# A change to a kernel

A Trainium2 kernel in raw Bass. Each change is traced through the code before it is run; then its result is given, and at the end why.

## The inputs

From the reference program:

~~~python
kernel_name = 'mk_decoder_postln_d1_seqx_r4_d24b9d'
~~~

The reference program's inputs, by name, type and shape:

~~~text
x: float32 [4, 1024, 256]
ctx_768: float32 [4, 77, 192]
L0_attn_g: float32 [256]
L0_attn_w_qkv: float32 [3072, 256]
L0_attn_w_out: float32 [256, 1024]
L0_attn_pm: float32 [2, 16, 16, 64]
L0_xattn_Wq: float32 [256, 256]
L0_xattn_bq: float32 [256]
L0_xattn_Wk: float32 [192, 256]
L0_xattn_bk: float32 [256]
L0_xattn_Wv: float32 [192, 256]
L0_xattn_bv: float32 [256]
L0_xattn_Wo: float32 [256, 256]
L0_xattn_bo: float32 [256]
L0_ffn_gate_w: float32 [8, 256]
L0_ffn_w_gate: float32 [8, 256, 352]
L0_ffn_w_up: float32 [8, 256, 352]
L0_ffn_w_down: float32 [8, 352, 256]
L0_ffn_sw_gate: float32 [256, 352]
L0_ffn_sw_up: float32 [256, 352]
L0_ffn_sw_down: float32 [352, 256]
L0_ffn_shared_gate_w: float32 [1, 256]
~~~

## The kernel

This version passes the check below. Parts that the changes do not touch are left out, as marked.

~~~python
from contextlib import ExitStack
import concourse.bass as bass
from concourse import mybir
F32 = mybir.dt.float32
BF16 = mybir.dt.bfloat16
F16 = mybir.dt.float16
I32 = mybir.dt.int32
ALU = mybir.AluOpType
ACT = mybir.ActivationFunctionType
AX = mybir.AxisListType
P = 128
D = 256
KD = D // P
H, DH = 16, 64
SEG, MEM = 128, 16
NK = SEG + MEM
HX, DX = 16, 16
NCTX, CCTX = 77, 192
E, I = 9, 352
NE = 8
IT = [(0, 128), (128, 128), (256, 96)]
ROPE_HALF = DH // 2
SCALE = DH ** -0.5
XSCALE = DX ** -0.5
CLAMP = 10000.0
RMS_EPS = 1.1920929e-07
LN_EPS = 1e-5
TT = 512
NB = TT // P
FLAT = (HX // 2) * NCTX
NCH = -(-FLAT // P)
OG = (HX // 2) * (DX + 1)
IP = 384
BB = 8
NQ = 2 * BB + NE - 1
CONTEXT = "ck . cv . cb .".split()
# ... lines 37 to 52 stand in the diff
        if q < NQ:
            pieces += [([("turn", q + 1)] if q + 1 < NQ else []) + [("both", q)]]
        pieces += [([("load", q + 3)] if q + 3 < NQ else []) + ([("flip", q - 1)] if 0 < q <= NQ else [])
                   + ([("back", q - 2)] if q >= 2 else [])]
    pieces[-1] += [("gather", t) for t in range(GATHERS)]
    return pieces
def combine_steps():
    pieces = []
    for t in range(BB):
        pieces += [[("add", t)] + ([("gather", t + GATHERS)] if t + GATHERS < BB else [])]
        if t % NB == NB - 1:
            pieces += [[("fs", t // NB)], [("fr", t // NB)], [("fn", t // NB)]]
    return pieces
M_USE, M_N = {}, 0
_shared = shared_steps()
_order = [step for mark in LAST_ROUTER for step in ([("rank",)] if mark == "kp" else _shared.pop(0) if mark == "+" else [])]
for _step in _order + sum(routed_steps(), []):
    if _step[0] in ("up", "down", "rank", "turn", "both", "flip", "back"):
        M_USE[_step] = M_N
        M_N += 2 if _step[0] in ("up", "both") else 1
CHUNKS = [0, 2, 1, 3, 4, 5]
MAGIC = float(0x5F3759DF)
PASSES = [(0, 0), (0, 1), (1, 0)]
W_SCALE, X_SCALE, H_SCALE = 64.0, 64.0, 32.0
class Ring:
    def __init__(self, sem, name, slots):
        self.slots = slots
        self.filled = [sem(f"{name}_filled{s}") for s in range(slots)]
        self.drained = [sem(f"{name}_drained{s}") for s in range(slots)]
    def full(self, base, k):
        return self.filled[k % self.slots], base + (k // self.slots + 1)
    def free(self, base, k):
        return self.drained[k % self.slots], base + (k // self.slots + 1)
    def done(self, base, k):
        return self.drained[k % self.slots], base + (k // self.slots + 2)
    def credit(self, eng):
        for s in self.drained:
            eng.sem_inc(s, 1)
# ... lines 91 to 100 left out
def rsqrt_steps(dve, chain, out, var, eps, tmp_a, tmp_b):
    chain.then(dve.tensor_scalar(tmp_a, var, eps, None, ALU.add))
    chain.then(dve.tensor_scalar(tmp_b.bitcast(I32), tmp_a.bitcast(I32), 1, None, ALU.logical_shift_right))
    chain.then(dve.tensor_scalar(out.bitcast(I32), tmp_b.bitcast(I32), -1.0, MAGIC, ALU.mult, ALU.add))
# ... lines 105 to 108 left out
def bcast(ap, axis, n):
    shape = list(ap.shape)
    return ap.unsqueeze(axis).broadcast_to(shape[:axis] + [n] + shape[axis:])
# ... lines 112 to 120 left out
def self_attention(nc, dram, keep, y_dram):
# ... lines 122 to 124 left out
    with ExitStack() as ctx:
        def sb(name, shape, dt=F32):
            return ctx.enter_context(nc.sbuf_tensor(name, shape, dt))
# ... lines 128 to 219 left out
        def _(sp):
            for ring in (rt, rq, rs, ro):
                ring.credit(sp)
            for s in (s_roped, s_store[0], s_store[1]):
                sp.sem_inc(s, 1)
# ... lines 225 to 233 left out
            def load(r, at):
                sp.dma_start(x[:, r, :], x_d[bass.ds(at, SEG), :]).then_inc(x_in[r], 16)
                sp.dma_start(rope[:, r, :, :], rope_d[bass.ds(at, SEG), :, :]).then_inc(x_in[r], 16)
            def reload(sg):
                sp.wait_ge(*rt.done(sg.t, sg.tu["x", 1]))
                sp.sem_inc(s_pace, 1)
                sp.wait_ge(s_rope, sg.n + 1)
                sp.sem_inc(s_pace, 1)
                load(sg.nxt, sg.n * SEG + 2 * SEG)
            def reload_residual(sg):
                sp.wait_ge(s_store[sg.cur], sg.turn * 16 + 17)
                sp.sem_inc(s_pace, 1)
                sp.dma_start(xr[:, sg.cur, :], x_d[bass.ds(sg.s * SEG + 2 * SEG, SEG), :]).then_inc(xr_in[sg.cur], 16)
# ... lines 247 to 249 left out
            def store(sg):
                sp.wait_ge(*rq.done(sg.q, sg.qu["y", 1]))
                sp.sem_inc(s_pace, 1)
                sp.dma_start(y_dram[bass.ds(sg.s * SEG, SEG), :], y[:, sg.cur, :]).then_inc(s_store[sg.cur], 16)
# ... lines 254 to 273 left out
        def _(pool):
            pool.memset(kz[:, :, :, :, 0:SEG], 0.0).then_inc(s_static, 1)
            pool.memset(v[:, :, :, DH:DH + 1], 1.0).then_inc(s_static, 1)
            def program(sg):
                for kind, k in sg.steps:
# ... lines 279 to 285 left out
                    if kind == "s" and k % 4 == 3:
                        for p in range(k - 3, k + 1):
                            pool.wait_ge(*rs.done(sg.sc, p))
                        pool.sem_inc(s_step, 1)
# ... lines 290 to 375 left out
        def _(dve):
# ... lines 377 to 400 left out
            def program(sg):
                cur, nxt, n = sg.cur, sg.nxt, sg.n
                for kind, k in sg.steps:
                    use = sg.tu.get((kind, k))
                    if kind == "x" and k == 0:
                        dve.wait_ge(x_in[nxt], sg.nturn * 32 + 32)
                        dve.tensor_copy(rms_seg[:, nxt:nxt + 1], rstd[:, bass.ds(n, 1)])
                        dve.tensor_scalar(rope_r[:, nxt, :, :], rope[:, nxt, :, :], rstd[:, bass.ds(n, 1)], None, ALU.mult).then_inc(s_rope, 1)
# ... lines 409 to 526 left out
def cross_attention_and_experts(nc, dram, keep, y_dram, out):
    batches = dram["ctx_t"].shape[0]
    tiles = dram["x"].shape[0] // TT // batches
    ident = keep["ident"]
    with ExitStack() as ctx:
        def sb(name, shape, dt=F32):
            return ctx.enter_context(nc.sbuf_tensor(name, shape, dt))
# ... lines 534 to 556 left out
        y1 = sb("y1", [P, 2, NB, D])
        SIL = 3
        def norm_buffers(name):
            return [sb(f"{name}_{part}", shape) for part, shape in (
                ("stats", [P, NB, 6]), ("mean_var", [P, NB, 2]), ("rstd", [P, NB]), ("tmp_a", [P, NB]), ("tmp_b", [P, NB]))]
        ln_attend, ln_final = norm_buffers("ln"), norm_buffers("ln_final")
        x1T = sb("x1_transposed", [P, KD, TT])
        oxT = x1T
        qT = sb("xq_transposed", [P, KD, TT])
        sc = sb("x_scores", [P, 2, KD, NCH * P])
        mx = sb("x_max", [P, 2, HX])
        pT = sb("x_probs_transposed", [P, 2, KD * NCH, P])
        rc = sb("x_recip", [P, HX])
        ox = sb("x_heads", [P, NB, D])
        x2 = sb("x2", [P, BB, D])
        x2T = x1T
        x2s = sb("x2_transposed_split", [P, 2, 2, KD, TT], F16)
        lg = sb("logits", [P, NB, E])
        top = sb("top", [P, 4, NB])
        ex = sb("expert_exp", [P, NB, NE])
        r8 = sb("router_tmp", [P, 4, NB, NE])
        gate = sb("shared_gate", [P, BB])
        sel = sb("chosen", [P, 2, BB, NE])
        wt = sb("choice_weights", [P, 2, BB])
        cum = sb("chosen_before", [P, BB + 1, NE])
        both_sel = sb("chosen_either", [P, BB, NE])
        lower = sb("rank_lower", [P, P])
        ones = sb("ones", [P, P])
        tiles_i = sb("expert_tiles_int", [P, 2, NE], I32)
        run = sb("expert_tiles_running", [P, 2, 2 * NE])
        place = sb("place", [P, BB, NE])
        place_of = sb("place_times_choice", [P, BB, NE])
        place2 = sb("place_chosen", [P, 2, BB])
        idx = sb("pair_place", [P, 2, BB], I32)
        qnum = sb("tile_number", [P, NQ])
        qcmp = sb("tile_past_expert", [P, NQ, NE])
        qexp = sb("tile_expert_f", [P, NQ])
        texp = sb("tile_expert", [P, NQ], I32)
        wt_u = sb("choice_weights_used", [P, 2, BB])
        sil = sb("silu_gate", [P, SIL, TT])
        hS32 = sb("hidden_shared", [P, len(IT), TT])
        hS = hS32[:, :, :].bitcast(F16).rearrange("p n (z t) -> p n z t", z=2)
        hQ = sb("hidden_routed", [P, 2, 2, IP], F16)
        xin = sb("pairs_in", [P, 3, D])
        xq = sb("pairs_transposed_split", [P, 2, 2, KD, P], F16)
        eo = sb("pairs_out", [P, 2, D])
        gath = sb("pairs_gathered", [P, 2, 2, D])
        gathered = [gath[:, 0], gath[:, 1], xin[:, 0:2], eo]
        acc = sb("acc", [P, BB, D])
        fin = sb("out_tile", [P, NB, D])
        pairs_dram = nc.dram_tensor("tokens_by_expert", [NQ * P, D], F32, kind="Internal").ap()
        values_dram = nc.dram_tensor("values_by_expert", [NQ * P, D], F32, kind="Internal").ap()
        ps_t = ctx.enter_context(nc.psum_tensor("ps2_t", [P, 2, 512], F32))
        ps_q = ctx.enter_context(nc.psum_tensor("ps2_q", [P, 2, 512], F32))
        ps_m = ctx.enter_context(nc.psum_tensor("ps2_m", [P, 4, 512], F32))
        T_FIRST = {"tx": 0, "a0": 2, "a1": 5, "a2": 8, "a3": 11, "to": 14, "t2": 16}
        T_N = 18
        Q_K, Q_V, Q_VB, Q_PREP = 0, 1, 2, 6
        Q_FIRST, Q_N = {}, 0
        for step in LAYER + ROUTER:
            if step in ("q", "o", "r") or step[0] in "sw":
                Q_FIRST[step] = Q_N
                Q_N += Q_COST[step[0]]
        RANK = M_USE["rank",]
        H_N = len(IT) * tiles + NQ
        rt = Ring(sem, "x_transpose", 2)
        rq = Ring(sem, "x_project", 2)
        rm = Ring(sem, "x_matrix", 4)
        T_TURNS, Q_TURNS, M_TURNS = T_N * tiles // 2, (Q_PREP + Q_N * tiles) // 2, M_N // 4
        s_w = sem("x_weights_loaded")
        s_ffn = [sem(f"expert_loaded{e}") for e in range(E)]
        s_ctx = sem("ctx_loaded")
        s_static = sem("x_static_ready")
        s_y1 = [sem("y1_loaded0"), sem("y1_loaded1")]
        s_kbd = sem("ctx_k_blocks_ready")
        s_chain = sem("attention_chain")
# ... lines 633 to 642 left out
        s_fin = sem("out_ready")
# ... lines 644 to 646 left out
        s_pace = sem("waited")
        s_epace = sem("tile_expert_waited")
        s_adopt = sem("batch_adopted")
# ... lines 650 to 659 left out
        LN_STEPS = 2 * NB + RSQRT_STEPS
        ROUTER_STEPS = 20
        CHAIN = 2 * LN_STEPS + ROUTER_STEPS
        PLACE_STEPS = 1 + BB + 15
        CHAIN_B = CHAIN * tiles + PLACE_STEPS
        FINAL_B = BB + 2 * LN_STEPS
        block = ctx.enter_context(nc.Block())
        class Tile:
            def __init__(self, i, off, j):
                self.i, self.off, self.j = i, off, j
                self.blocks = self.before(NB)
                self.ip, self.it, self.tQ = self.batches(Q_TURNS), self.before(T_N // 2), Q_PREP + Q_N * j
                self.chain = self.batches(CHAIN_B) + j * CHAIN
                self.im = self.batches(M_TURNS)
            def batches(self, per):
                return self.i * per + self.off * per
            def before(self, per):
                return self.i * (per * tiles) + (self.off * tiles + self.j) * per
            def rows(self):
                return bass.ds(self.before(TT), TT)
        class Stage:
# ... lines 681 to 688 left out
            def steps(self):
                f = self.experts
                pieces = [([("cut", e)], None) for e in range(E)] if self.first else []
                if f:
                    pieces = [([], f)] * LATER + [(piece, f) for piece in routed_steps()]
# ... lines 694 to 698 left out
                for step, a in work:
# ... lines 700 to 703 left out
                    while given < len(pieces) and (given < dot if self.first else given * dots < dot * len(pieces)):
                        yield from ((piece, pieces[given][1]) for piece in pieces[given][0])
                        given += 1
                for piece, of in pieces[given:]:
                    yield from ((step, of) for step in piece)
                combine, shared = combine_steps() if f else [], shared_steps()
                if self.tiles:
                    for step in LAST_ROUTER:
                        if step == "scatter":
                            yield ("scatter",), self.tiles[0]
# ... lines 714 to 722 left out
        def each_stage(eng, program):
            program(Stage(0, 0, None, True, first=True))
            with eng.Fori(0, batches - 2) as i:
                program(Stage(i, 1, 0, True))
            program(Stage(batches - 2, 1, 0, False))
            program(Stage(batches - 1, None, 0, False))
        def per_slot(f, n, slots, per=16):
            each = len(range(n % slots, NQ, slots))
            return f.batches(per * each) + per * (n // slots + 1)
        small = [(wq[:, :, :], dram["xWq"].rearrange("(k p) n -> p k n", p=P)),
                 (wk[:, 0, :], dram["xWk"][0:P, :]), (wk[0:CCTX - P, 1, :], dram["xWk"][P:CCTX, :]),
                 (wv[:, 0, :], dram["xWv"][0:P, :]), (wv[0:CCTX - P, 1, :], dram["xWv"][P:CCTX, :]),
                 (wo[:, :, :], dram["xWo"].rearrange("(k p) n -> p k n", p=P)),
                 (bq[:, :], dram["xbq"]), (bk[:, :], dram["xbk"]),
                 (bv[:, :], dram["xbv"].partition_broadcast(NCTX)), (bo[:, :], dram["xbo"].partition_broadcast(P)),
                 (spread[:, :], dram["spread"]), (maskv[:, :, :], dram["maskv"]), (maskk[:, :], dram["maskk"]),
                 (rev[:, :], dram["rev"]), (lower[:, :], dram["lower"]), (qnum[:, :], dram["qnum"]), (gw[:, :, :], dram["router"].rearrange("(k p) e -> p k e", p=P))]
        def staging(e):
            flat = hS32[:, :, :].rearrange("p n t -> p (n t)") if e % 2 else acc[:, 0:6, :].rearrange("p t d -> p (t d)")
            gate, up = (flat[:, w * KD * IP:(w + 1) * KD * IP].rearrange("p (k i) -> p k i", k=KD) for w in range(2))
            return gate, up, (xin if e % 2 else fin)[:, 0:len(IT), :]
        def staged(e):
            gate, up, down = staging(e)
            return [(gate, lambda d: d["w_gate"][e].rearrange("(k p) m -> p k m", p=P)),
                    (up, lambda d: d["w_up"][e].rearrange("(k p) m -> p k m", p=P)),
                    (down[:, 0:2, :], lambda d: d["w_down"][e, 0:2 * P, :].rearrange("(n p) d -> p n d", p=P)),
                    (down[0:I - 2 * P, 2, :], lambda d: d["w_down"][e, 2 * P:I, :])]
        def splits(e):
            gate, up, down = staging(e)
            last = I - 2 * P
            return [(gate, wg[:, :, :, e, :]), (up, wu[:, :, :, e, :]), (down[:, 0:2, :], wd[:, :, e, 0:2, :]),
                    (down[0:last, 2:3, :], wd[0:last, :, e, 2:3, :])]
        @block.sync
        def _(sp):
            for ring in (rt, rq, rm):
                ring.credit(sp)
            for s in (s_x1, s_x2, s_exp, s_out, s_val[0], s_val[1]):
                sp.sem_inc(s, 1)
            sp.sem_inc(s_x2lo, KD)
            sp.sem_inc(s_hlo, SIL)
            def load(a):
                if a.j == 0:
                    ctx_t = dram["ctx_t"][bass.ds(a.batches(1), 1), :, :].rearrange("b c k -> (b c) k")
                    sp.dma_start(ctxT[:, 0, :], ctx_t[0:P, :]).then_inc(s_ctx, 16)
                    sp.dma_start(ctxT[0:CCTX - P, 1, :], ctx_t[P:CCTX, :]).then_inc(s_ctx, 16)
                sp.dma_start(y1[:, a.j, :, :], y_dram[a.rows(), :].rearrange("(t p) d -> p t d", p=P)).then_inc(s_y1[a.j], 16)
            for dst, src in small[:4]:
                sp.dma_start(dst, src).then_inc(s_w, 16)
            load(Tile(0, 0, 0))
            for dst, src in small[4:]:
                sp.dma_start(dst, src).then_inc(s_w, 16)
            sp.wait_ge(s_static, 6)
            sp.dma_start(pairs_dram.rearrange("(t p) d -> p t d", p=P), bcast(gath[:, 0, 0, :], 1, NQ)).then_inc(s_zero, 16)
            def program(stage):
                if stage.first:
                    for e in range(E):
                        if e >= 2:
                            sp.wait_ge(s_wlo, e - 1)
                        for dst, part in staged(e):
                            sp.dma_start(dst, part(dram)).then_inc(s_ffn[e], 16)
                for step, a in stage.steps():
                    if step == "n1s" and stage.following(a):
                        sp.wait_ge(s_x2, a.blocks + 1)
                        load(stage.following(a))
                    elif step[0] == "load":
                        q = step[1]
                        if q == 0:
                            sp.wait_ge(s_scat, a.batches(16 * 2 * BB) + 16 * 2 * BB)
                        if q >= 3:
                            sp.wait_ge(*rm.full(a.batches(M_TURNS), M_USE["turn", q - 3]))
                        sp.dma_start(xin[:, q % 3, :], pairs_dram[q * P:(q + 1) * P, :]).then_inc(s_xin[q % 3], 16)
                    elif step[0] == "back":
                        q = step[1]
                        sp.wait_ge(*rm.done(a.batches(M_TURNS), M_USE[step]))
                        sp.dma_start(values_dram[q * P:(q + 1) * P, :], eo[:, q % 2, :]).then_inc(s_val[q % 2], 16)
                    elif step[0] == "fn":
                        h = step[1]
                        sp.wait_ge(s_fin, a.batches(BB) + (h + 1) * NB)
                        sp.dma_start(out[bass.ds(a.batches(BB * P) + h * NB * P, NB * P), :].rearrange("(t p) d -> p t d", p=P),
                                     fin[:, :, :]).then_inc(s_out, 16)
            each_stage(sp, program)
            sp.wait_ge(s_out, 16 * tiles * batches + 1)
        @block.gpsimd
        def _(pool):
            pool.memset(va[:, :, DX:DX + 1], 1.0).then_inc(s_static, 1)
            pool.memset(sc[:, :, :, FLAT:NCH * P], 0.0).then_inc(s_static, 1)
            pool.memset(ones[:, :], 1.0).then_inc(s_static, 1)
            pool.memset(cum[:, 0, :], 0.0).then_inc(s_static, 1)
            pool.memset(run[:, :, 0:NE], 0.0).then_inc(s_static, 1)
            pool.memset(gath[:, 0, 0, :], 0.0).then_inc(s_static, 1)
            pool.wait_ge(s_w, 16 * len(small))
            def program(stage):
                for step, a in stage.steps():
                    if step == "tx":
                        pool.wait_ge(*rt.full(a.it, T_FIRST["tx"] + 1))
                        for t in range(NB):
                            pool.tensor_tensor(y1[:, a.j, t, :], y1[:, a.j, t, :], bo[:, :], ALU.add).then_inc(s_x1b, 1)
                    elif step[0] == "s" and a:
                        t = int(step[1])
                        pool.wait_ge(s_max, a.blocks + (t + 1))
                        x = sc[:, t % 2, :, 0:FLAT].rearrange("p g (h k) -> p g h k", k=NCTX)
                        pool.tensor_tensor(x, x, bcast(mx[:, t % 2, :].rearrange("p (g h) -> p g h", g=KD), 3, NCTX),
                                           ALU.subtract).then_inc(s_sub, 1)
                    elif step == "t2":
                        for k in range(KD):
                            pool.wait_ge(*rt.done(a.it, T_FIRST["t2"] + k))
                            pool.tensor_tensor(x2s[:, a.j, 1, k, :], x2T[:, k, :], x2s[:, a.j, 0, k, :],
                                               ALU.subtract).then_inc(s_x2lo, 1)
                    elif step[0] == "scatter":
                        pool.wait_ge(s_zero, 16)
                        pool.wait_ge(s_adopt, a.batches(1) + 1)
                        pool.wait_ge(s_x2, a.batches(BB) + BB + 1)
                        pool.sem_inc(s_pace, 1)
                        for t in range(BB):
                            for z in range(2):
                                pool.indirect_dma_start(pairs_dram, bass.IndirectOffsetOnAxis(ap=idx[:, z, t:t + 1], axis=0),
                                                        x2[:, t, :], None).then_inc(s_scat, 16)
                    elif step[0] == "gather":
                        t = step[1]
                        if t == 0:
                            for n in range(2):
                                last = max(range(n, NQ, 2))
                                pool.wait_ge(s_val[n], per_slot(a, last, 2) + 1)
                        if t >= GATHERS:
                            pool.wait_ge(s_add, a.batches(BB) + (t - GATHERS + 1))
                        pool.sem_inc(s_pace, 1)
                        for z in range(2):
                            pool.indirect_dma_start(gathered[t % GATHERS][:, z, :], None, values_dram,
                                                    bass.IndirectOffsetOnAxis(ap=idx[:, z, t:t + 1], axis=0)
                                                    ).then_inc(s_gath[t % GATHERS], 16)
            each_stage(pool, program)
        @block.tensor
        def _(pe):
            pe.wait_ge(s_w, 16 * len(small))
            pe.wait_ge(s_static, 6)
            rows = [P, CCTX - P]
            def program(stage):
                expert = {}
                def turn(src, use, ready):
                    for k in range(KD):
                        pe.wait_ge(*rt.free(a.it, use + k))
                        for t in range(NB):
                            if k == 0:
                                pe.wait_ge(*ready(t))
                            ins = pe.transpose(ps_t[:, (use + k) % 2, t * P:(t + 1) * P],
                                               src[:, t, k * P:(k + 1) * P], ident[:, :])
                        ins.then_inc(rt.filled[(use + k) % 2], 1)
                def turned(use):
                    for k in range(KD):
                        pe.wait_ge(*rt.done(a.it, use + k))
                def context_keys():
                    pe.wait_ge(s_ctx, a.batches(32) + 32)
                    pe.wait_ge(*rq.free(a.ip, Q_K))
                    for g in range(KD):
                        for k in range(2):
                            ins = pe.matmul(ps_q[:, 0, g * NCTX:(g + 1) * NCTX], wk[0:rows[k], k, g * P:(g + 1) * P],
                                            ctxT[0:rows[k], k, :], start=(k == 0), stop=(k == 1))
                    ins.then_inc(rq.filled[0], 1)
                def context_values():
                    pe.wait_ge(*rq.free(a.ip, Q_V))
                    for k in range(2):
                        ins = pe.matmul(ps_q[0:NCTX, 1, 0:D], ctxT[0:rows[k], k, :], wv[0:rows[k], k, :],
                                        start=(k == 0), stop=(k == 1))
                    ins.then_inc(rq.filled[1], 1)
                def value_blocks():
                    pe.wait_ge(*rq.done(a.ip, Q_V))
# ... lines 889 to 904 left out
                def scores(t):
                    if t == 0:
                        for g in range(KD):
                            pe.wait_ge(*rq.done(a.ip, a.tQ + Q_FIRST["q"] + g))
                        pe.wait_ge(s_kbd, a.batches(KD) + KD)
# ... lines 910 to 948 left out
                def router():
                    turned(T_FIRST["t2"])
                    use = a.tQ + Q_FIRST["r"]
                    pe.wait_ge(*rq.free(a.ip, use))
                    for t in range(NB):
# ... lines 954 to 957 left out
                def rank():
                    pe.wait_ge(s_chain, a.batches(CHAIN_B) + (CHAIN * tiles + 1 + BB))
                    pe.wait_ge(*rm.free(a.im, RANK))
                    before, count = ps_m[:, RANK % 4, 0:BB * NE], ps_m[:, RANK % 4, BB * NE:(BB + 1) * NE]
                    pe.matmul(before, lower[:, :], both_sel[:, :, :], start=True, stop=False)
                    pe.matmul(before, ones[:, :], cum[:, 0:BB, :], start=False, stop=True)
                    pe.matmul(count, ones[:, :], cum[:, BB, :], start=True, stop=True).then_inc(rm.filled[RANK % 4], 1)
                def shared_up(j, n):
                    if n == 0:
                        pe.wait_ge(s_wlo, E)
                        pe.wait_ge(s_x2lo, a.batches(KD * tiles) + KD * (j + 2))
                    m0, m = IT[n]
                    for w, mat in enumerate((wg, wu)):
                        use = M_USE["up", j, n] + w
                        pe.wait_ge(*rm.free(a.im, use))
                        for k in range(KD):
                            for p, (zw, zx) in enumerate(PASSES):
                                ins = pe.matmul(ps_m[0:m, use % 4, :], mat[:, zw, k, NE, m0:m0 + m], x2s[:, j, zx, k, :],
                                                start=(k == 0 and p == 0), stop=(k == KD - 1 and p == 2))
                        ins.then_inc(rm.filled[use % 4], 1)
                def shared_down(j, u):
                    if u == 0:
                        pe.wait_ge(s_hlo, a.batches(len(IT) * tiles) + (len(IT) * (j + 1) + SIL))
                    use = M_USE["down", j, u]
                    pe.wait_ge(*rm.free(a.im, use))
                    for t in (2 * u, 2 * u + 1):
                        for n, (m0, m) in enumerate(IT):
                            for p, (zh, zw) in enumerate(PASSES):
                                ins = pe.matmul(ps_m[:, use % 4, (t % 2) * D:(t % 2 + 1) * D],
                                                hS[0:m, n, zh, t * P:(t + 1) * P], wd[0:m, zw, NE, n, :],
                                                start=(n == 0 and p == 0), stop=(n == len(IT) - 1 and p == 2))
                    ins.then_inc(rm.filled[use % 4], 1)
                def turn_pairs(q):
                    use = M_USE["turn", q]
                    pe.wait_ge(s_xin[q % 3], per_slot(a, q, 3))
                    pe.wait_ge(*rm.free(a.im, use))
                    for k in range(KD):
                        ins = pe.transpose(ps_m[:, use % 4, k * P:(k + 1) * P], xin[:, q % 3, k * P:(k + 1) * P], ident[:, :])
                    ins.then_inc(rm.filled[use % 4], 1)
                def routed_up(q):
                    if q == 0:
                        pe.wait_ge(s_adopt, a.batches(1) + 1)
                        pe.sem_inc(s_epace, 1)
                    expert[q] = pe.value_load(texp[0:1, q:q + 1], min_val=0, max_val=(NE - 1) * IP)
                    pe.wait_ge(*rm.done(a.im, M_USE["turn", q]))
                    for w, mat in enumerate((wg, wu)):
                        use = M_USE["both", q] + w
                        pe.wait_ge(*rm.free(a.im, use))
                        for k in range(KD):
                            for p, (zw, zx) in enumerate(PASSES):
                                w_e = mat[:, zw, k, :, :].rearrange("p e m -> p (e m)")[:, bass.ds(expert[q], IP)]
                                ins = pe.matmul(ps_m[:, use % 4, 0:IP], xq[:, q % 2, zx, k, :], w_e,
                                                start=(k == 0 and p == 0), stop=(k == KD - 1 and p == 2))
                        ins.then_inc(rm.filled[use % 4], 1)
                def flip(q):
                    use = M_USE["flip", q]
                    pe.wait_ge(*rm.done(a.im, M_USE["both", q] + 1))
                    pe.wait_ge(*rm.free(a.im, use))
                    for n in range(len(IT)):
                        part = slice(n * P, (n + 1) * P)
                        ins = pe.transpose(ps_m[:, use % 4, part], sil[:, (len(IT) * tiles + q) % SIL, part], ident[:, :])
                    ins.then_inc(rm.filled[use % 4], 1)
                def routed_down(q):
                    pe.wait_ge(*rm.done(a.im, M_USE["flip", q]))
                    use = M_USE["back", q]
                    pe.wait_ge(*rm.free(a.im, use))
                    for n, (m0, m) in enumerate(IT):
                        for p, (zh, zw) in enumerate(PASSES):
                            w_t = wd[0:m, zw, :, :, :].rearrange("p e n d -> p (e n d)")[:, bass.ds(expert[q] * (len(IT) * D // IP) + n * D, D)]
                            ins = pe.matmul(ps_m[:, use % 4, 0:D], hQ[0:m, q % 2, zh, n * P:(n + 1) * P], w_t,
                                            start=(n == 0 and p == 0), stop=(n == len(IT) - 1 and p == 2))
                    ins.then_inc(rm.filled[use % 4], 1)
                    expert.pop(q)
                for step, a in stage.steps():
                    if step == "ck":
                        context_keys()
                    elif step == "cv":
                        context_values()
# ... lines 1036 to 1051 left out
                    elif step == "t2":
                        turn(x2[:, NB * a.j:NB * a.j + NB, :], T_FIRST["t2"], lambda t: (s_x2, a.blocks + (t + 2)))
                    elif step == "r":
                        router()
                    elif step == "kp":
                        rank()
                    elif step[0] == "up":
                        shared_up(*step[1:])
                    elif step[0] == "down":
# ... lines 1061 to 1071 left out
        def _(dve):
            def norm_stats(buffers, chain, src):
                st, ag = buffers[:2]
                for t in range(NB):
# ... lines 1076 to 1078 left out
                dve.sem_inc(s_step, 1)
                for t in range(NB):
# ... lines 1081 to 1086 left out
            def norm_scale(buffers, src, dst, signal):
                _, ag, rstd, _, _ = buffers
                for t in range(NB):
# ... lines 1090 to 1093 left out
            def program(stage):
                chain, final = Chain(s_chain, dve), Chain(s_final, dve)
# ... lines 1096 to 1152 left out
                def chosen(z):
                    return sel[:, z, NB * a.j:NB * a.j + NB, :]
                def first_of(k, vals, m):
                    chain.then(dve.tensor_reduce(m, vals, AX.X, ALU.max))
                    chain.then(dve.tensor_tensor(eq, vals, bcast(m, 2, NE), ALU.is_equal))
                    chain.then(dve.tensor_tensor(eq, eq, bcast(rev[:, :], 1, NB), ALU.mult))
                    chain.then(dve.tensor_reduce(pick, eq, AX.X, ALU.max))
                    chain.then(dve.tensor_tensor(k, eq, bcast(pick, 2, NE), ALU.is_equal))
                def router_shift():
                    use = a.tQ + Q_FIRST["r"]
                    dve.wait_ge(*rq.full(a.ip, use))
                    dve.tensor_scalar(lg[:, :, :], ps_q[:, use % 2, 0:NB * E].rearrange("p (t e) -> p t e", t=NB),
# ... lines 1165 to 1170 left out
                    first_of(chosen(1), e2, m2)
                def router_weights():
                    blocks = slice(NB * a.j, NB * a.j + NB)
                    chain.then(dve.tensor_tensor(tmp, m1, m2, ALU.add))
                    chain.then(dve.tensor_scalar(tmp, tmp, W_SCALE * H_SCALE, None, ALU.mult))
                    chain.then(dve.reciprocal(tmp, tmp))
                    chain.then(dve.tensor_tensor(wt[:, 0, blocks], m1, tmp, ALU.mult))
                    chain.then(dve.tensor_tensor(wt[:, 1, blocks], m2, tmp, ALU.mult))
                    chain.then(dve.tensor_scalar(gate[:, blocks], gate[:, blocks], 1.0, W_SCALE * H_SCALE, ALU.add, ALU.mult))
                    chain.then(dve.reciprocal(gate[:, blocks], gate[:, blocks]))
                    assert chain.at == CHAIN, chain.at
                def count_before():
                    chain.start(a.batches(CHAIN_B) + tiles * CHAIN)
                    chain.then(dve.tensor_tensor(both_sel[:, :, :], sel[:, 0], sel[:, 1], ALU.add))
                    for t in range(BB):
                        chain.then(dve.tensor_tensor(cum[:, t + 1, :], cum[:, t, :], both_sel[:, t, :], ALU.add))
                def find_places():
                    dve.wait_ge(*rm.full(a.im, RANK))
                    chain.then(dve.tensor_scalar(tiles_i[:, 0, :], ps_m[:, RANK % 4, BB * NE:(BB + 1) * NE], P - 1.0, None, ALU.add))
                    chain.then(dve.tensor_scalar(tiles_i[:, 1, :], tiles_i[:, 0, :], 7, None, ALU.logical_shift_right))
                    chain.then(dve.tensor_copy(run[:, 0, NE:], tiles_i[:, 1, :]))
                    for n, far in enumerate((1, 2, 4)):
                        src, dst = run[:, n % 2], run[:, (n + 1) % 2]
                        chain.then(dve.tensor_tensor(dst[:, NE:], src[:, NE:], src[:, NE - far:2 * NE - far], ALU.add))
                    upto = run[:, 1]
                    dve.scalar_tensor_tensor(out=place[:, :, :], in0=bcast(upto[:, NE - 1:2 * NE - 1], 1, BB), scalar=float(P),
                                             in1=ps_m[:, RANK % 4, 0:BB * NE].rearrange("p (t e) -> p t e", t=BB),
                                             op0=ALU.mult, op1=ALU.add).then_inc(rm.drained[RANK % 4], 1)
                    dve.wait_ge(*rm.done(a.im, RANK))
                    for z in range(2):
                        chain.then(dve.tensor_tensor(place_of[:, :, :], place[:, :, :], sel[:, z], ALU.mult))
                        chain.then(dve.tensor_reduce(place2[:, z, :], place_of[:, :, :], AX.X, ALU.add))
                    chain.then(dve.tensor_copy(idx[:, :, :], place2[:, :, :]))
                    chain.then(dve.tensor_tensor(qcmp[:, :, :], bcast(qnum[:, :], 2, NE), bcast(upto[:, NE:], 1, NQ), ALU.is_ge))
                    chain.then(dve.tensor_reduce(qexp[:, :], qcmp[:, :, :], AX.X, ALU.add))
                    chain.then(dve.tensor_scalar(qexp[:, :], qexp[:, :], NE - 1.0, float(IP), ALU.min, ALU.mult))
                    chain.then(dve.tensor_copy(texp[:, :], qexp[:, :]))
                    dve.tensor_copy(wt_u[:, :, :], wt[:, :, :]).then_inc(s_adopt, 1)
                    assert chain.at == PLACE_STEPS, chain.at
                def times_up(k, use, cols):
                    dve.wait_ge(*rm.done(a.im, use))
                    dve.wait_ge(*rm.full(a.im, use + 1))
                    h = sil[0:cols[0], k % SIL, 0:cols[1]]
                    dve.scalar_tensor_tensor(out=h, in0=ps_m[0:cols[0], (use + 1) % 4, 0:cols[1]], scalar=H_SCALE / (W_SCALE * X_SCALE),
                                             in1=h, op0=ALU.mult, op1=ALU.mult).then_inc(rm.drained[(use + 1) % 4], 1)
                def add_shared(j, u):
                    use = M_USE["down", j, u]
                    dve.wait_ge(*rm.full(a.im, use))
                    for t in (2 * u, 2 * u + 1):
                        n = NB * j + t
                        ins = dve.scalar_tensor_tensor(out=acc[:, n, :], in0=ps_m[:, use % 4, (t % 2) * D:(t % 2 + 1) * D],
                                                       scalar=gate[:, n:n + 1], in1=x2[:, n, :], op0=ALU.mult, op1=ALU.add)
                    ins.then_inc(rm.drained[use % 4], 1)
                def pairs_lo(q):
                    use = M_USE["turn", q]
                    dve.wait_ge(s_xqhi, a.batches(NQ) + (q + 1))
                    dve.scalar_tensor_tensor(out=xq[:, q % 2, 1], in0=ps_m[:, use % 4, 0:D].rearrange("p (k t) -> p k t", k=KD),
                                             scalar=X_SCALE, in1=xq[:, q % 2, 0], op0=ALU.mult, op1=ALU.subtract
                                             ).then_inc(rm.drained[use % 4], 1)
                def add_routed(t):
                    if t == 0:
                        for u in range(2):
                            for j in range(tiles):
                                dve.wait_ge(*rm.done(a.im, M_USE["down", j, u]))
                    dve.wait_ge(s_gath[t % GATHERS], a.batches(32 * BB // GATHERS) + 32 * (t // GATHERS + 1))
                    def weighted(z):
                        return dve.scalar_tensor_tensor(out=acc[:, t, :], in0=gathered[t % GATHERS][:, z, :], scalar=wt_u[:, z, t:t + 1],
                                                        in1=acc[:, t, :], op0=ALU.mult, op1=ALU.add)
                    final.then(weighted(0))
                    weighted(1).then_inc(s_add, 1)
                for step, a in stage.steps():
                    if step[0] == "cut":
                        e = step[1]
                        dve.wait_ge(s_whi, e + 1)
                        for src, dst in splits(e):
                            ins = dve.scalar_tensor_tensor(out=dst[:, 1], in0=src, scalar=W_SCALE, in1=dst[:, 0],
                                                           op0=ALU.mult, op1=ALU.subtract)
                        ins.then_inc(s_wlo, 1)
                    elif step == "cv":
                        context_values()
                    elif step == "cb":
                        value_blocks()
                    elif step == "n1s":
                        chain.start(a.chain)
                        dve.wait_ge(s_y1[a.j], a.batches(16) + 16)
                        norm_stats(ln_attend, chain, y1[:, a.j])
                    elif step == "n1r" or step == "n2r":
                        norm_root(ln_attend, chain)
                    elif step == "n1n":
                        norm_scale(ln_attend, y1[:, a.j], y1[:, a.j], s_x1)
                    elif step[0] == "s" and a:
                        maxima(int(step[1]))
# ... lines 1263 to 1272 left out
                    elif step == "n2n":
                        norm_scale(ln_attend, y1[:, a.j], x2[:, NB * a.j:NB * a.j + NB, :], s_x2)
                    elif step == "r1":
                        router_shift()
                    elif step == "r2":
                        dve.wait_ge(s_ex, a.before(2) + 2)
                        first_of(chosen(0), ex[:, :, :], m1)
                    elif step == "r3":
                        router_second()
                    elif step == "r4":
                        router_weights()
                    elif step == "k0":
                        count_before()
                    elif step == "k1":
                        find_places()
                    elif step[0] == "up":
                        _, j, n = step
                        times_up(len(IT) * j + n, M_USE[step], (IT[n][1], TT))
                    elif step[0] == "hi":
                        _, j, n = step
                        k, m = len(IT) * j + n, IT[n][1]
                        dve.wait_ge(s_hhi, a.batches(H_N) + (k + 1))
                        dve.tensor_tensor(hS[0:m, n, 1, :], sil[0:m, k % SIL, :], hS[0:m, n, 0, :], ALU.subtract
                                          ).then_inc(s_hlo, 1)
                    elif step[0] == "down":
# ... lines 1298 to 1302 left out
                    elif step[0] == "flip":
                        q = step[1]
                        use = M_USE[step]
                        dve.wait_ge(s_hhi, a.batches(H_N) + (len(IT) * tiles + q + 1))
                        dve.tensor_tensor(hQ[:, q % 2, 1, :], ps_m[:, use % 4, 0:IP], hQ[:, q % 2, 0, :], ALU.subtract
                                          ).then_inc(rm.drained[use % 4], 1)
                    elif step[0] == "add":
                        if step[1] == 0:
                            final.start(a.batches(FINAL_B))
                        add_routed(step[1])
                    elif step[0] == "fs":
                        h = step[1]
                        dve.wait_ge(s_add, a.batches(BB) + NB * (h + 1))
                        norm_stats(ln_final, final, acc[:, NB * h:NB * h + NB, :])
                    elif step[0] == "fr":
                        norm_root(ln_final, final)
                    elif step[0] == "fn":
                        h = step[1]
                        dve.wait_ge(s_out, a.batches(16 * tiles) + (16 * h + 1))
                        norm_scale(ln_final, acc[:, NB * h:NB * h + NB, :], fin, s_fin)
            each_stage(dve, program)
        @block.scalar
        def _(act):
            act.wait_ge(s_w, 16 * len(small))
            act.wait_ge(s_static, 6)
            def program(stage):
# ... lines 1329 to 1353 left out
                def router_exponentials():
                    act.wait_ge(s_chain, a.chain + (2 * LN_STEPS + 2))
                    act.activation(ex[:, :, :], r8[:, 3, :, :], ACT.Exp).then_inc(s_ex, 1)
                    act.activation(gate[:, NB * a.j:NB * a.j + NB], lg[:, :, NE], ACT.Exp, scale=-1.0).then_inc(s_ex, 1)
                def silu(k, use, cols):
                    act.wait_ge(*rm.full(a.im, use))
                    if k < len(IT) * tiles + SIL:
                        act.wait_ge(s_hlo, a.batches(len(IT) * tiles) + min(max(k + 1, SIL), len(IT) * tiles + SIL))
# ... lines 1362 to 1378 left out
                for step, a in stage.steps():
# ... lines 1380 to 1397 left out
                        take_tile(oxT, T_FIRST["to"])
                    elif step == "t2":
                        for k in range(KD):
                            use = T_FIRST["t2"] + k
# ... lines 1402 to 1405 left out
                    elif step == "re":
                        router_exponentials()
                    elif step[0] == "up":
                        _, j, n = step
                        silu(len(IT) * j + n, M_USE[step], (IT[n][1], TT))
                    elif step[0] == "hi":
                        _, j, n = step
                        k, m = len(IT) * j + n, IT[n][1]
                        act.wait_ge(*rm.done(a.im, M_USE["up", j, n] + 1))
# ... lines 1415 to 1432 left out
def constants(np, n):
# ... lines 1434 to 1442 left out
    return {
        "rope": np.stack([cos, sin, -sin], axis=1).astype(np.float32),
# ... lines 1445 to 1454 left out
def laid_out(np, a):
# ... lines 1456 to 1472 left out
    return {
        "x": x.reshape(-1, D), "rope": rope, **pos,
        "attn_g": a["L0_attn_g"].reshape(KD, P).T, "w_qkv": np.concatenate([qk, v], axis=1),
# ... lines 1476 to 1484 left out
def kernel(**inputs):
# ... lines 1486 to 1491 left out
    dram = {k[3:]: nc.dram_tensor(k, v.shape, mybir.dt.from_np(v.dtype), kind="ExternalInput").ap() for k, v in arrays.items()}
# ... lines 1493 to 1496 left out
~~~

## The check

Each version is built for the chip and then run in the instruction-level simulator with its race detector on. The run must end, and the outputs must be finite and agree with the reference within bounds. A version can fail by a data race, a semaphore race, a deadlock, NaN or inf, wrong values, a read of memory that it has not written, or a refusal by the build. The simulator fills memory that was never written with NaN and refuses most reads of bytes that still belong to an earlier tile.

## Change 1, to the kernel above

~~~diff
--- before.py
+++ after.py
@@ -37,16 +37,16 @@
 LAYER = ("n1s . n1r . n1n . tx . q . s0 . . s1 . e0 . a0 . w0 s2 . e1 . a1 . w1 s3 . . e2 . a2 . w2 . e3 . a3 . w3 . to . o . "
          "n2s . n2r . n2n .").split()
 ROUTER = "t2 . r . r1 . re . r2 . r3 . r4 .".split()
-LAST_ROUTER = ("t2 + r + c c r1 + c c re c c r2 c + r3 + r4 c c k0 + c c kp c c k1 scatter c + + + + + +").split()
+LAST_ROUTER = ("t2 + r + c c r1 + c c re + r2 r3 r4 k0 + kp k1 scatter c c c + + c c c c + + c c c + + +").split()
 LATER = 4
 GATHERS = 4
 Q_COST = {"q": 2, "s": 4, "w": 1, "o": 2, "r": 1}
 def shared_steps():
     pieces = []
     for j in range(2):
-        pieces += [[("up", j, 0)], [("up", j, 1), ("hi", j, 0)], [("up", j, 2), ("hi", j, 1)], [("hi", j, 2)],
-                   [("down", j, 0)], [("down", j, 1)]]
-    return pieces
+        pieces += [[("up", j, 1), ("hi", j, 0)], [("up", j, 2), ("hi", j, 1)], [("hi", j, 2)]]
+        pieces += ([[("up", 1, 0)]] if j == 0 else []) + [[("down", j, 0)], [("down", j, 1)]]
+    return [[("up", 0, 0)]] + pieces
 def routed_steps():
     pieces = [[("load", 0), ("load", 1)], [("load", 2), ("turn", 0)]]
     for q in range(NQ + 2):
~~~

### Trace

1. Diff, in order.
 - `LAST_ROUTER`: moves the `c` marks (combine pieces) and `+` marks (shared pieces) around `r2 r3 r4 k0 kp k1 scatter`. This touches acc, idx, wt, wt_u, gathered, s_add, s_gath, s_adopt and the position of `("rank",)` in M_USE.
 - `shared_steps`: ("up", 1, 0) moves ahead of ("down", 0, 0). This touches sil, hS, the ps_m banks, rm, s_hlo and s_hhi.

2. Do the piece counts still match? The old string has 14 `c` and 12 `+`. The new `c` marks are 2+2+3+4+3 = 14. The new `+` marks are 5 before kp, then 2+2+3, making 12. `combine_steps` yields 8 adds plus 6 norm pieces, 14. The new `shared_steps` yields 1+6+5 = 12. No piece is lost.

3. M_USE and PSUM banks: five pieces now precede kp. up00 takes uses 0-1, up01 2-3, up02 4-5, up10 6-7, and rank takes 8, bank 0. Then down00 is 9, down01 10, up11 11-12, up12 13-14, down10 15, down11 16. The old rank was also 8 (three ups, two downs), and M_N is unchanged. Every user takes its bank from `use % 4`, and the numbering follows the emission order, since `M_USE` is filled by walking `LAST_ROUTER` with the shared pieces, then the routed ones.

4. Can up10 overwrite a live sil slot? Its k is 3, slot 0. `silu` waits for s_hlo at min(max(4, 3), 9) = 4 above the base; 3 are credited and hi00 supplies the fourth. hi00 and hi02 both precede up10 in the list, so no cycle appears there. hS is rewritten by hi10, hi11 and hi12, which are still listed after down00 and down01. The ACT wait that guards this is `rm.full` in `silu` for up11, which PE signals after down00 and down01. x2s for j=1 comes from t2, the first mark, and n=0 of j=1 waits for s_x2lo at KD*3. This part holds.

5. acc: does down00 overwrite the previous batch's sums? `add_shared(0, u)` writes acc[0..3]. down00 is the sixth `+`, after seven `c` marks: add0..add3, fs0, fr0, fn0. These all run on DVE, with fn0 listed first. down10 is the eleventh `+`, after all 14 `c`, so acc[4..7] has been consumed too. The new placement respects acc.

6. Where does k1 now stand relative to the combine? Before k1 the old string had 2+2+2+1+2+2+2 = 13 `c`, so add7 (piece 11) came earlier. The new string has only 4 before k1: add0+gather4, add1+gather5, add2+gather6, add3+gather7. add4..add7 are pieces 8 to 11, in the `c c c c` group after scatter. A middle stage combines batch i while its tiles belong to batch i+1 (`Stage(i, 1, 0, True)`), so k1 works for the next batch.

7. What does k1 overwrite? `find_places` holds `chain.then(dve.tensor_copy(idx[:, :, :], place2[:, :, :]))` and `dve.tensor_copy(wt_u[:, :, :], wt[:, :, :])`. Both tensors have a single copy, with no batch index.

8. idx: gathers 4..7 of batch i read `idx[:, z, t:t + 1]` on the Pool queue. gather7 waits for s_add at base+4, which add3 gives. Does anything make DVE wait for that gather before k1? The wait on it is `dve.wait_ge(s_gath[t % GATHERS], ...)` in `add_routed(7)`, now after k1. k1 itself waits for `rm.full` and `rm.done` of RANK; PE's rank waits for s_chain and `rm.free`. r2 waits for s_ex. Pool's increments visible to PE, such as s_x2lo, come from t2, which Pool issues before these gathers. No printed edge carries a gather4..7 completion to the DVE copy into idx. The gather reads and the DVE write are unordered, and an indirect gather could even use the next batch's places.

9. wt_u: add4..add7 use `scalar=wt_u[:, z, t:t + 1]` for batch i. k1 has already copied batch i+1's weights there, and both are in DVE program order. Blocks 4..7 of each combined batch with a following one are therefore weighted by another batch's choice weights. That is finite and wrong on every schedule.

10. Does this hang? gather7 needs add3, listed before k1; scatter waits for s_adopt from k1 and s_x2 from n2n. add4 waits for gathers issued before scatter. No cycle is seen. Lines 714 to 722, which emit the combine pieces, are omitted; the marks otherwise fix the order.

11. Weighing: two faults follow from moving nine combine pieces behind k1. The idx race occurs at the first stage that has both a combine and following tiles, while the wt_u error shows only when outputs are compared. With the race detector on, the unordered idx accesses should be reported first; wrong values are the runner-up.

Verdict before the run: it fails with a data race (chance of passing: 3 in 100).

### Result

The version failed with a data race.

~~~text
RaceCondition: Single-core race (core 0)
WRITE(pair_place) without proper synchronization with prior op READ(pair_place) that updates values_gathered0 to 48, but this WRITE only waited on values_gathered0 >= 32.
Prior Instruction I-2962 :  PL DMACopy out=[dt.float32@pairs_gathered_set:[[1024, 128], [1, 256]]] in=[dt.float32@values_by_expert_set:[[256, 2944], [1, 256]], dt.int32@pair_place_set+4:[[16, 128], [1, 1]], R[Pool_last_index_2960]] queue=qPoolDynamic mode=Copy oob_is_err=True cce_op=AluOpType.bypass single_packet=False ant_dge_precooked=False  update:S[values_gathered0]+=16
Current Instruction I-14654 : DVE TensorCopy wait:S[attention_chain]>=R[DVE_tmp_14651] out=[dt.int32@pair_place_set:[[16, 128], [1, 16]]] in=[dt.float32@place_chosen_set:[[16, 128], [1, 16]]]  update:S[attention_chain]++1
~~~

## Trying a fix

Step 8 found this: I-2962 is gather4 reading `pair_place`, I-14654 is k1's `idx` copy. The gather raises `values_gathered0` to 48; DVE had waited only for 32. A repair must put `add_routed(4)` to `add_routed(7)` before k1, which also cures step 9.

~~~diff
--- before.py
+++ after.py
@@ -38,5 +38,5 @@
          "n2s . n2r . n2n .").split()
 ROUTER = "t2 . r . r1 . re . r2 . r3 . r4 .".split()
-LAST_ROUTER = ("t2 + r + c c r1 + c c re + r2 r3 r4 k0 + kp k1 scatter c c c + + c c c c + + c c c + + +").split()
+LAST_ROUTER = ("t2 + r + c c r1 + c c re + r2 r3 r4 k0 + kp c c c + + c c c c c c k1 scatter + + c + + +").split()
 LATER = 4
 GATHERS = 4
~~~

Thirteen `c` marks now precede k1, as before the change, so every gather is awaited and `wt_u` is free before adoption; one remains after it. Five `+` marks still precede kp and the total stays twelve. Rank holds use 8, bank 0, until k1; its next user, use 12, follows k1. fn1 precedes down10, protecting acc. The remaining risk is the earlier up10 meeting an omitted ACT wait, a fault the first message could have hidden. Chance of passing: 84 in 100.

The patched version failed with a data race.

~~~text
RaceCondition: Single-core race (core 0)
WRITE(acc) without proper synchronization with prior op READ(acc) which is DVE instruction #2229, but this WRITE is only synchronized with DVE instructions through #2228.
Prior Instruction I-14680 : DVE TensorScalarPtr wait:S[out_stored]>=R[DVE_tmp_14677] out=[dt.float32@out_tile_set:[[1024, 128], [1, 256]]] in=[dt.float32@acc_set:[[2048, 128], [1, 256]], dt.float32@ln_final_mean_var_set:[[8, 128], [1, 1]], dt.float32@ln_final_rstd_set:[[4, 128], [1, 1]]] op0=AluOpType.subtract reverse0=False op1=AluOpType.mult reverse1=False apply_transpose=False is_tensor_scalar_addr=False is_scalar_tensor_tensor=False is_tensor_tensor_scan=False negate_second_output=False  update:S[out_ready]++1
[cut]
~~~

### A second try, on top of the first

The first fault is gone; one that it hid shows. I-14680 is fn0's first operation, #2229: it waits on `out_stored`, reads block 0 of `acc` and raises `out_ready`. The current instruction is cut; by the code it is likely down00's write in `add_shared(0, 0)`. That write waits for `rm.full`, and PE's down00 waits for `s_hlo`, last raised by hi02, before fn0. So DVE is covered only through #2228. The original had r3's chained operations between fn0 and down00; change 1 put only `+ +` after fn0. The repair needs a chained DVE operation there: k0, between fn0 and both writes to acc, supplies nine. down10 and down11 are covered, since hi12 follows fn1 and PE waits for its `s_hlo`.

~~~diff
--- before.py
+++ after.py
@@ -38,5 +38,5 @@
          "n2s . n2r . n2n .").split()
 ROUTER = "t2 . r . r1 . re . r2 . r3 . r4 .".split()
-LAST_ROUTER = ("t2 + r + c c r1 + c c re + r2 r3 r4 k0 + kp c c c + + c c c c c c k1 scatter + + c + + +").split()
+LAST_ROUTER = ("t2 + r + c c r1 + c c re + r2 r3 r4 c c c k0 + kp + + c c c c c c k1 scatter + + c + + +").split()
 LATER = 4
 GATHERS = 4
~~~

fs0, fr0 and fn0 now precede k0, whose chain signals and waits on DVE after fn0, so down00 and down01 write acc behind a known completion. Counts stay at fourteen `c` and twelve `+`, and rank keeps use 8. The six combine pieces before k1 still end with fr1, and fs1's `s_add` wait covers `wt_u`. The main risk is the body of `Chain.then`, which is left out, or another reuse exposed by the new order. Chance of passing: 83 in 100.

The patched version passed the check.

The pass bears out k0 between fn0 and the acc writes, and add 4 to 7 before k1; that `Chain.then` orders them on DVE itself rests on its left-out body. The printed `rank` also waits on `s_chain` for the last operation of k0, and PE issues down00 after it. The second try was wrong to derive #2228 from hi02: r2, r3, r4, k0, fs0 and fr0 stand between hi02 and fn0, while #2228 is directly before fn0's first operation, so the cover up to there must come from a later wait, likely a chained one of fr0, whose body is left out. Neither repair was the only one: second copies of `idx` and `wt_u`, picked by batch, could replace the moved adds, and any signal that fn0's last operation or a later DVE compute instruction raises at completion, and that the write to acc waits for, could replace k0. The patched version was not run on a chip, and the runs do not show that the acc pair, two DVE instructions in order, would go wrong there. It cures both faults by order, with no new wait, but gives up part of the change: one combine piece instead of ten follows k1, as before change 1. `shared_steps` stays as changed.

## Why change 1 failed

An engine may overwrite a single-copy tensor only when waits, direct or through other engines, or an explicit drain order the write after the completion of each earlier read. Before the change, 13 combine pieces preceded `k1`, so add 4 to 7 had waited for every gather and used `wt_u` first.

A second fault showed once the first was gone: the check asks the same of two DVE instructions. Program order alone did not cover the reads of acc by fn0 before the later write, by the code down00's. Formerly both hi02, whose `s_hlo` signal PE's down00 awaits, and the chained operations of `r3` stood between fn0 and down00; change 1 put both before fn0.

The `idx` race could harm a chip too, depending on timing: no printed wait orders the pair.

The trace in hindsight. The forecast was right. Step 8 decided it, with the order found in step 6. The 14 `c`, 12 `+`, rank use 8 and nine moved pieces hold on a recount. Step 5 fell short: it gave the order of fn0 and down00 correctly, but took program order on DVE as enough for acc, and the run of the first try reported that pair's kind of race. The result settles the doubt of step 11 about which fault is met first. Step 9's `wt_u` fault is real by the code but was not run alone; the patched version does not have it, since add 7 precedes `k1` there. Step 10 leaned on omitted lines and said so; the pass of the patched version, which keeps the early up10, fits step 4, but it does not test step 10, since it no longer has the order that step 10 judged.

To carry over. When a schedule string moves combine steps past the step that prepares the next batch, list each single-copy tensor that step overwrites (here `idx` and `wt_u` among them), and check that every reader of the old batch, DMA index reads included, is waited for before it. For a buffer read and rewritten by one engine, as acc is, look for a semaphore wait that covers the read, or an explicit drain, between the two as well: listing them in order did not satisfy the check.
